# A change to a kernel

A Trainium2 kernel in raw Bass. Each change is traced through the code before it is run; then its result is given, and at the end why.

## The inputs

From the reference program:

~~~python
kernel_name = 'mk_decoder_preln_d1_seqx_r8_2d640b'
~~~

The reference program's inputs, by name, type and shape:

~~~text
x: float32 [8, 128, 512]
ctx_4096: float32 [8, 128, 512]
L0_attn_w_q: float32 [512, 4096]
L0_attn_w_k: float32 [512, 1024]
L0_attn_w_v: float32 [512, 1024]
L0_attn_w_o: float32 [4096, 512]
L0_ffn_gate_qweight: int32 [64, 1376]
L0_ffn_gate_scales: float16 [4, 1376]
L0_ffn_gate_zeros: int32 [4, 172]
L0_ffn_up_qweight: int32 [64, 1376]
L0_ffn_up_scales: float16 [4, 1376]
L0_ffn_up_zeros: int32 [4, 172]
L0_ffn_down_qweight: int32 [172, 512]
L0_ffn_down_scales: float16 [11, 512]
L0_ffn_down_zeros: int32 [11, 64]
~~~

## The kernel

This version passes the check below. Parts that the changes do not touch are left out, as marked.

~~~python
from contextlib import ExitStack
import numpy as np
import concourse.bass as bass
from concourse import mybir
ALU = mybir.AluOpType
ACT = mybir.ActivationFunctionType
AX_X = mybir.AxisListType.X
F32 = mybir.dt.float32
F32R = mybir.dt.float32r
F16 = mybir.dt.float16
I32 = mybir.dt.int32
I8 = mybir.dt.int8
P = 128
EPS = 1e-5
MASKED = -1e30
NIBBLES = 8
PRIME = 2
def decoder_kernel(nc, x, ctx_in, ctx_turned, w_q, w_k, w_v, w_o,
                   gate_q, gate_s, gate_z, up_q, up_s, up_z, down_q, down_s, down_z, out):
    NB, S, H = x.shape
    T = NB * S
    HC = H // P
    NG = w_k.shape[1] // P
    HG = w_q.shape[1] // w_k.shape[1]
    HALF = 512
    NH = T // HALF
    BH = HALF // S
    INTER = gate_q.shape[1]
    NT = (INTER + P - 1) // P
    SCALE = float(P) ** -0.5
    assert S == P and H == HALF and NH == 2 and HG == 4 and NG % 2 == 0
    HBLK = ["k", "v"] + [f"q{j}" for j in range(HG)]
    BLOCKS = [(u, 1) for u in HBLK] + [(u, 0) for u in HBLK]
    NBLK = len(BLOCKS)
    FILL = {0: [0], 1: [1, 2], 2: [3, 4], 3: [5], 4: [6], 5: [7], 6: [8], 7: [9], 8: [10], 10: [11]}
    TURN_V = {1: (1, 0, 4), 2: (1, 4, 9), 3: (1, 9, 13), 4: (1, 13, 16), 8: (0, 0, 4), 9: (0, 4, 10), 10: (0, 10, 16)}
    SPLIT_V = {5: 1, 11: 0}
    UNPACK = {0: 1, 9: 2, 10: 3}
    TURN, PV, OUT, ADD = 1, 2, 3, 4
    SLOTS = NB + OUT
    LAST_FILL = {0: [0, 1], 1: [2, 3], 2: [4], 3: [5]}
    LAST_TURN_V = 1
    LAST_SLOTS = NB + 1
    AT_NORM2, AT_SIM, AT_NORM3 = 3, 4, 6
    EARLY = 4
    STRIPS = 2 * HC + (NT + 1) // 2
    STEPS = 2
    STRIP_LOADS = 16 * 2
    QUAD = 32
    WORDS = 8
    assert STRIPS == 2 * (NG - 1) and 2 * H <= INTER and INTER % (2 * NIBBLES) == 0
    RING_GU, RING_D, RING_I, LAG = 4, 3, 3, 2
    SPLIT = {0: ["o0", "o1"], 1: ["o2", "o3"], 2: ["k"], 3: ["v"], 4: ["q0"], 5: ["q1"], 6: ["q2"], 7: ["q3"]}
    FIRST_UNITS = len(HBLK)
    UNITS = len(HBLK) + HG
    FIRST_DVE = (1, 3)
    WARM_FIRST, WARM_NEXT = 15, {0: 6, 3: 4}
    with ExitStack() as stack:
        def sem(name):
            return stack.enter_context(nc.semaphore(name))
        def allocator(scope):
            return lambda name, shape, dt=F32: scope.enter_context(nc.sbuf_tensor(name, shape, dt))
        sb = allocator(stack)
        xacc = sb("xacc", [P, NB, H])
        xn = sb("xn", [P, 2, H])
        ident = sb("ident", [P, P])
# ... lines 67 to 100 left out
        psum = stack.enter_context(nc.psum_tensor("psum", [P, 8, HALF], F32))
        BK_S, BK_T, BK_PV, BK_O, BK_VT, BK_PROJ = 0, 2, 4, 6, 1, (3, 5)
        BK_XT, BK_XS, BK_XC, BK_FT = BK_VT, 7, 3, 5
        zeros_gu = nc.dram_tensor("zeros_gu", [2, z_rows[0], WORDS * NIBBLES], I32)
        zeros_d = nc.dram_tensor("zeros_d", [z_rows[1], WORDS * NIBBLES], I32)
        unpacked_w = nc.dram_tensor("unpacked_w", [STRIPS, P, INTER], F32)
        with ExitStack() as scope:
# ... lines 108 to 124 left out
            vt = sb("vt", [P, 2, HALF])
            v_raw = sb("v_raw", [P, BH, P])
            v_hi = sb("v_hi", [P, NB, P], F32R)
            v_lo = sb("v_lo", [P, NB, P], F32R)
            probs = sb("probs", [P, 2, HG, P])
            pt = sb("pt", [P, HG, P])
            pt_hi = sb("pt_hi", [P, HG, P], F32R)
            pt_lo = sb("pt_lo", [P, HG, P], F32R)
            at_hi = sb("at_hi", [P, 2, HG, P], F32R)
            at_lo = sb("at_lo", [P, 2, HG, P], F32R)
# ... lines 135 to 182 left out
        v_turned = sem("v_turned")
        vt_hi = sem("vt_hi")
        vt_lo = sem("vt_lo")
        score_done = sem("score_done")
        masked = sem("masked")
# ... lines 188 to 190 left out
        prob_ready = sem("prob_ready")
        pt_turned = sem("pt_turned")
        pt_done = sem("pt_done")
        pthi_ready = sem("pthi_ready")
        ptlo_ready = sem("ptlo_ready")
        pv_done = sem("pv_done")
        athi_ready = sem("athi_ready")
# ... lines 198 to 235 left out
        FIRST_BLOCKS = len(HBLK)
        CTX_BLOCKS = NG * NBLK
        LAST = NG - 1
        ATT = NG * NB
        TILE_LOADS = 16 * 2
        GU = 2 * HC
        GU_AT = (0, 1, 2, 3, 5, 6, 8, 9)
        D_AT = (4, 10, 7, 11)
        ACT_AT = (0, 1, 4, 7)
        LAST_WINDOW = NT + LAG - 2
        def gu_at(n, k):
            return GU_AT[k] if n >= LAG else k if n else GU + k
        def d_at(c, j):
            return D_AT[j] if c + LAG < NT else j
        def length(n):
            return GU * (n < NT) + GU * (n == 0) + HC * (n >= LAG)
        def part_count(n, k):
            return sum(length(i) for i in range(n)) + k + 1
        def by_act(n, k):
            if n >= LAG:
                return k in (ACT_AT if n < NT - 1 else ACT_AT + (D_AT[HC - 1],) if n < NT else (0,))
            return k in ((0, 1, GU, GU + 1) if n == 0 else (0, 1))
        def copied(n, k):
            mine = by_act(n, k)
            count = sum(by_act(i, j) == mine for i in range(n + 1) for j in range(length(i) if i < n else k + 1))
            return act_out if mine else dve_out, count
        def part_ahead(n, k):
            return (n, k - HC) if k >= HC else (n - 1, k - HC + length(n - 1))
        LATE = BH + 1
        def out_bank(g, u):
            return BK_T if g is not LAST and u % 2 else BK_O
        def third_bank(b):
            return BK_XT if b >= LATE and b % 2 else BK_FT
        def part(w, k):
            return psum[0:w, 2 * (k % HC):2 * (k % HC) + NH, :].rearrange("p a b -> p (a b)")
        SUMS_BEFORE = 2 * (NT - LAG - 1)
        Y_POOL = (3, 6)
        FIRST_TURN = (BK_T, BK_VT, BK_PV, BK_O, BK_T, BK_VT, BK_T, BK_VT)
        def first_xn(b):
            return probs[:, 0].rearrange("p a b -> p (a b)") if b == BH - 1 else xn[:, b % 2, :]
        def weight(unit, raw=False):
            kind, j = unit[0], int(unit[1:] or 0)
            if raw:
                return {"k": lambda: wk_raw[:], "v": lambda: wv_raw[:],
                        "q": lambda: wq_raw[:, :, j * P:(j + 1) * P], "o": lambda: wo_raw[:, j]}[kind]()
            return {"k": lambda: (wk_hi[:], wk_lo[:]), "v": lambda: (wv_hi[:], wv_lo[:]),
                    "q": lambda: (wq_hi[:, j], wq_lo[:, j]), "o": lambda: (wo_hi[:, j], wo_lo[:, j])}[kind]()
        def width(n):
            return min(P, INTER - n * P)
        block = stack.enter_context(nc.Block())
        @block.sync
        def _(sp):
# ... lines 288 to 313 left out
            def load_strip(i):
                r = i % 2
                for q, _, rows, at, to, n in strip_parts(i):
                    sp.dma_start(u_q[0:rows, r, to:to + n],
                                 q[:, at:at + n].unsqueeze(1).to_broadcast([rows // NIBBLES, NIBBLES, n])
                                 ).then_inc(ld_u[r], 16)
            def load_zeros(i):
                for _, z, rows, at, to, n in strip_parts(i):
                    sp.dma_start(u_zn[0:rows, to:to + n], z[:, at:at + n].to_broadcast([rows, n])).then_inc(ld_zn, 16)
            def store_strip(i):
                n = INTER if i < 2 * HC else 2 * H
                sp.dma_start(unpacked_w[i, :, 0:n], u_q[:, i % 2, 0:n].bitcast(F32)).then_inc(st_u[i % 2], 16)
            def load_gate_up(n):
                c0, w = n * P, width(n)
                for m in range(2):
                    sp.dma_start(gw[:, n % RING_GU, m, :, 0:w].bitcast(F32),
                                 unpacked_w[m * HC:(m + 1) * HC, :, c0:c0 + w].rearrange("c p n -> p c n")
                                 ).then_inc(ld_gu[n % RING_GU], 16)
            def load_down(c):
                w = width(c)
                sp.dma_start(dw[0:w, c % RING_D, :].bitcast(F32),
                             unpacked_w[2 * HC + c // 2, 0:w, (c % 2) * H:(c % 2 + 1) * H]).then_inc(ld_d[c % RING_D], 16)
# ... lines 336 to 355 left out
            load_zeros(0)
            for g in range(NG):
                before = g * UNITS + (0 if g == 0 else HG)
                if g + 1 < NG:
                    sp.wait_ge(w_lo, before + 1)
                    load_w("k", g + 1)
# ... lines 362 to 404 left out
        def _(pe):
            for s in (score_done, pt_done, pv_done, o_done):
                pe.sem_inc(s, PRIME)
            def passes(dst, a_hi, a_lo, b_hi, b_lo, start, stop):
                pe.matmul(dst, a_hi, b_hi, start=start, stop=False)
                pe.matmul(dst, a_hi, b_lo, start=False, stop=False)
                return pe.matmul(dst, a_lo, b_hi, start=False, stop=stop)
            def turn_tile(bank, src):
                for c in range(HC):
                    mm = pe.transpose(psum[:, bank, c * P:(c + 1) * P], src[:, c * P:(c + 1) * P], ident[:])
                return mm
            def project(unit, n, bank):
                hi, lo = weight(unit)
                cols = slice(n * HALF, (n + 1) * HALF)
                for c in range(HC):
                    mm = passes(psum[:, bank, :], hi[:, c, :], lo[:, c, :], xt_hi[:, c, cols],
                                xt_lo[:, c, cols], c == 0, c == HC - 1)
                mm.then_inc(proj_done, 1)
            def turn_v(n):
                for k in range(BH):
                    mm = pe.transpose(psum[:, BK_VT, k * P:(k + 1) * P], vt[:, n, k * P:(k + 1) * P], ident[:])
                mm.then_inc(vt_done, 1)
            def warm(n):
                for _ in range(n):
                    pe.matmul(psum[:, BK_S, 0:P], ident[:], ident[:], start=True, stop=True)
# ... lines 430 to 437 left out
            def project_first(unit, bank):
                hi, lo = weight(unit)
                cols = slice(0, HALF)
                pe.wait_ge(w_hi, 1)
                pe.wait_ge(ln_hi[0], BH - 1)
# ... lines 443 to 467 left out
            def out_heads(g, u):
                step = g * NB
                pe.wait_ge(atlo_ready, step + u + 1 + PRIME)
                pe.wait_ge(w_lo, g * UNITS + FIRST_UNITS + HG)
                pe.wait_ge(o_added, step + u + PRIME - (g is not LAST))
                for j in range(HG):
                    mm = passes(psum[:, out_bank(g, u), :], at_hi[:, u % 2, j, :], at_lo[:, u % 2, j, :],
                                wo_hi[:, j, :], wo_lo[:, j, :], j == 0, j == HG - 1)
                mm.then_inc(o_done, 1)
            def cross_scores(b):
                if 0 <= b < NB:
                    pe.wait_ge(ln_hi[1], b + 1)
                    pe.wait_ge(ld_cxt, 16 * 2)
                    if b >= 1:
                        pe.wait_ge(xs_exp, b)
                    for c in range(HC):
                        mm = pe.matmul(psum[:, BK_XS, 0:P], query_t[:, b % 2, c, :],
                                       cxt[:, c, b * P:(b + 1) * P], start=(c == 0), stop=(c == HC - 1))
                    mm.then_inc(xs_done, 1)
            def turn_queries(b):
                if 0 <= b < NB:
                    pe.wait_ge(ln_ready[1], b + 1)
                    if b >= 1:
                        pe.wait_ge(ln_hi[1], b)
                    else:
                        pe.wait_ge(vt_lo, NG * NH)
                    turn_tile(BK_XT, xn[:, b % 2, :]).then_inc(ln_turned[1], 1)
            def cross_output(b):
                if 0 <= b < NB:
                    pe.wait_ge(xs_prob, b + 1)
                    pe.wait_ge(ld_cx, 16)
                    if b == 0:
                        pe.wait_ge(proj_out, CTX_BLOCKS)
                    else:
                        pe.wait_ge(x_added, b)
                    pe.matmul(psum[:, BK_XC, :], xprobs[:, b % 2, :], cx[:, b, :],
                              start=True, stop=True).then_inc(xc_done, 1)
            def turn_third(b):
                if 0 <= b < NB:
                    pe.wait_ge(ln_ready[2], b + 1)
                    if b >= LATE:
                        pe.wait_ge(ln_lo[2], b - 1)
                        pe.wait_ge(ln_hi[1], NB)
                    elif b >= 1:
                        pe.wait_ge(ln_lo[2], b)
                    else:
                        pe.wait_ge(proj_out, CTX_BLOCKS)
                    turn_tile(third_bank(b), xm[:, b % 2, :]).then_inc(ln_turned[2], 1)
            def scores(g, t):
                step, blocks = g * NB, g * NBLK + FIRST_BLOCKS
                pe.wait_ge(masked, step + t + PRIME)
                pe.wait_ge(proj_out, blocks + (0 if t < BH else len(HBLK)))
                for j in range(HG):
                    mm = pe.matmul(psum[:, BK_S, j * P:(j + 1) * P],
                                   qt[:, j, t * P:(t + 1) * P], kt[:, t * P:(t + 1) * P],
                                   start=True, stop=True)
                mm.then_inc(score_done, 1)
            def turn_values(g, n):
                pe.wait_ge(proj_out, g * NBLK + FIRST_BLOCKS + BLOCKS.index(("v", n)) + 1)
                pe.wait_ge(vt_lo, g * NH + (2 - n))
                turn_v(n)
            def fill(g, i):
                blocks = g * NBLK + FIRST_BLOCKS
                unit, n = BLOCKS[i]
                k = HBLK.index(unit)
                pe.wait_ge(w_lo, g * UNITS + (k + 1 if n == 1 else FIRST_UNITS + HG + k + 1))
                pe.wait_ge(proj_out, blocks + i - 1)
                project(unit, n, BK_PROJ[i % 2])
            def values(g, u):
                step = g * NB
                pe.wait_ge(ptlo_ready, step + u + 1 + PRIME)
                pe.wait_ge(vt_lo, g * NH + (1 if u < BH else 2))
                pe.wait_ge(atlo_ready, step + u + PRIME)
                passes(psum[:, BK_PV, :], v_hi[:, u, :], v_lo[:, u, :],
                       pt_hi[:].rearrange("p a b -> p (a b)"), pt_lo[:].rearrange("p a b -> p (a b)"),
                       True, True).then_inc(pv_done, 1)
            def group(g):
                for t in range(SLOTS):
                    if t < NB:
                        scores(g, t)
                    for i in FILL.get(t, ()):
                        fill(g, i)
                    if t == NB + 1:
                        out_heads(g, t - OUT)
                    if PV <= t < NB + PV:
                        values(g, t - PV)
                    if t >= OUT and t != NB + 1:
                        out_heads(g, t - OUT)
            def last_group():
                step = LAST * NB
                for t in range(LAST_SLOTS):
                    if t < NB:
                        scores(LAST, t)
                    if t >= 1:
                        u = t - 1
                        if u == 0:
                            pe.wait_ge(o_added, step + PRIME)
                        pe.wait_ge(prob_ready, step + u + 1)
                        pe.wait_ge(ptlo_ready, step + u + PRIME)
                        for j in range(HG):
                            mm = pe.transpose(psum[:, BK_T, j * P:(j + 1) * P], probs[:, u % 2, j, :], ident[:])
                        mm.then_inc(pt_done, 1)
                    if t == LAST_TURN_V:
                        turn_values(LAST, 1)
                    for i in LAST_FILL.get(t, ()):
                        fill(LAST, i)
                    cross_scores(t - AT_SIM)
                    if t >= EARLY:
                        out_heads(LAST, t - 2)
                    if t >= 1:
                        values(LAST, t - 1)
                    if 2 <= t < EARLY:
                        out_heads(LAST, t - 2)
                    turn_third(t - AT_NORM3)
                    turn_queries(t - AT_NORM2)
                    cross_output(t - AT_SIM)
            with pe.Fori(0, LAST) as g:
                group(g)
            last_group()
            def part_free(n, k):
                if (n, k) >= (0, HC):
                    done, count = copied(*part_ahead(n, k))
                    pe.wait_ge(done, count)
            def gate_up_half(n, c, m, k, h):
                w, r = width(n), n % RING_GU
                cols = slice(h * HALF, (h + 1) * HALF)
                dst = psum[0:w, 2 * (k % HC) + h, :]
                pe.matmul(dst, gw[:, r, m, c, 0:w], ft_hi[:, c, cols], start=True, stop=False)
                return pe.matmul(dst, gw[:, r, m, c, 0:w], ft_lo[:, c, cols], start=False, stop=True)
            def gate_up(n, c, m):
                k = gu_at(n, 2 * c + m)
                if c == 0 and m == 0:
                    pe.wait_ge(ld_gu[n % RING_GU], (n // RING_GU + 1) * TILE_LOADS)
                part_free(n, k)
                for h in range(NH):
                    mm = gate_up_half(n, c, m, k, h)
                mm.then_inc(part_done, 1)
            def first_half(k, h):
                if k >= HC:
                    done, count = copied(0, h * GU + k - HC)
                    pe.wait_ge(done, count)
                gate_up_half(0, k // 2, k % 2, k, h).then_inc(part_done, 1)
            def down_half(c, j, h, bank):
                w, r, i = width(c), c % RING_D, c % RING_I
                cols = slice(h * HALF, (h + 1) * HALF)
                weights = dw[0:w, r, j * P:(j + 1) * P]
                pe.matmul(psum[:, bank, :], weights, int_hi[0:w, i, cols], start=True, stop=False)
                return pe.matmul(psum[:, bank, :], weights, int_lo[0:w, i, cols], start=False, stop=True)
            def down(c, j):
# ... lines 617 to 620 left out
                part_free(c + LAG, k)
                for h in range(NH):
                    mm = down_half(c, j, h, 2 * (k % HC) + h)
                mm.then_inc(part_done, 1)
# ... lines 625 to 633 left out
            pe.wait_ge(ln_lo[2], BH)
            pe.wait_ge(o_added, ATT + PRIME)
            pe.wait_ge(ld_gu[0], TILE_LOADS)
            first_half(0, 0)
# ... lines 638 to 672 left out
            pe.wait_ge(intlo_ready, NT)
            for h in range(NH):
                for j in range(HC):
                    bank = h * HC + j
# ... lines 677 to 688 left out
        def _(act):
            def split_first(unit):
                act.copy(weight(unit)[0], weight(unit, raw=True)).then_inc(w_hi, 1)
            def tile_first(b, k, hi, bank):
                act.wait_ge(ln_turned[k], b + 1)
                act.copy(hi[:, :, b * P:(b + 1) * P],
                         psum[:, bank, :].rearrange("p (c t) -> p c t", c=HC)).then_inc(ln_hi[k], 1)
            def project_out(unit, n, bank):
                cols = slice(n * HALF, (n + 1) * HALF)
                dst = vt[:, n] if unit == "v" else kt[:, cols] if unit == "k" else qt[:, int(unit[1:]), cols]
                if unit[0] == "q":
                    act.mul(dst, psum[:, bank, :], SCALE).then_inc(proj_out, 1)
                else:
                    act.copy(dst, psum[:, bank, :]).then_inc(proj_out, 1)
            def v_first(n):
                act.copy(v_hi[:, n * BH:(n + 1) * BH, :],
                         psum[:, BK_VT, :].rearrange("p (a b) -> p a b", a=BH)).then_inc(vt_hi, 1)
            def first_unit(i):
                act.wait_ge(ld_w[HBLK[i][0]], 16)
                split_first(HBLK[i])
            def normalise(b, k, dst):
                act.wait_ge(rstd_ready[k], b + 1)
                if b >= 2:
                    act.wait_ge(ln_turned[k], b - 1)
                act.activation(dst[:, b % 2, :], xacc[:, b, :], ACT.Identity, bias=shift[:, b:b + 1],
                               scale=rstd[:, b:b + 1]).then_inc(ln_ready[k], 1)
            def first_out(i):
                act.wait_ge(proj_done, i + 1)
                project_out(HBLK[i], 0, BK_PROJ[i % 2])
            def first_tile(b):
                tile_first(b, 0, xt_hi, FIRST_TURN[b])
            def first_norm(b):
                act.wait_ge(first_shift, b // 2 + 1 if b < BH else b - 1)
                if b >= 2:
                    act.wait_ge(ln_turned[0], b - 1)
                act.activation(first_xn(b), xacc[:, b, :], ACT.Identity, bias=shift[:, b:b + 1],
                               scale=rstd[:, b:b + 1]).then_inc(first_act, 1)
# ... lines 726 to 751 left out
            def second_norm(b):
                if 0 <= b < NB:
                    normalise(b, 1, xn)
            def third_norm(b):
                if 0 <= b < NB:
                    normalise(b, 2, xm)
            def queries_out(b):
                if 0 <= b < NB:
                    act.wait_ge(ln_turned[1], b + 1)
                    if b >= 2:
                        act.wait_ge(xs_done, b - 1)
                    act.mul(query_t[:, b % 2], psum[:, BK_XT, :].rearrange("p (c t) -> p c t", c=HC),
                            SCALE).then_inc(ln_hi[1], 1)
            def third(b):
                if 0 <= b < NB:
                    tile_first(b, 2, ft_hi, third_bank(b))
            def exponentials(g, t):
                act.wait_ge(neg_ready, g * NB + t + 1)
                for j in range(HG):
                    e = act.activation(probs[:, t % 2, j, :], probs[:, t % 2, j, :], ACT.Exp,
                                       bias=negmax[:, t % 2, j:j + 1],
                                       accum_out=rowsum[:, t % 2, j:j + 1])
                e.then_inc(exp_done, 1)
            def values_first(g, n):
                act.wait_ge(vt_done, 3 - n)
                act.wait_ge(pv_done, g * NB + (0 if n == 1 else BH) + PRIME)
                v_first(n)
            def values_rounded(g, n):
                act.wait_ge(v_turned, g * NH + (2 - n))
                act.wait_ge(pv_done, g * NB + (0 if n == 1 else BH) + PRIME)
                act.copy(v_hi[:, n * BH:(n + 1) * BH, :], v_raw[:]).then_inc(vt_hi, 1)
            def fill_out(g, i):
                unit, n = BLOCKS[i]
                act.wait_ge(proj_done, g * NBLK + FIRST_BLOCKS + i + 1)
                if unit == "v":
                    act.wait_ge(vt_done, 1)
                    act.wait_ge(v_turned, g * NH)
                else:
                    act.wait_ge(score_done, g * NB + (0 if n == 1 else BH) + PRIME)
                project_out(unit, n, BK_PROJ[i % 2])
            def heads_first(g, u):
                act.wait_ge(pv_done, g * NB + u + 1 + PRIME)
                act.wait_ge(o_done, g * NB + u - 1 + PRIME)
                act.copy(at_hi[:, u % 2], psum[:, BK_PV, :].rearrange("p (a b) -> p a b", a=HG)
                         ).then_inc(athi_ready, 1)
            def split_out(g, unit):
                if unit == "o0":
                    act.wait_ge(ld_w["o"], g * 16 + 16)
                    act.wait_ge(o_done, g * NB + PRIME)
                split_first(unit)
            def split_next(g, unit):
                act.wait_ge(ld_w[unit[0]], g * 16 + 32)
                act.wait_ge(proj_done, g * NBLK + FIRST_BLOCKS + BLOCKS.index((unit, 1)) + 1)
                split_first(unit)
            def group(g):
                step = g * NB
                for t in range(SLOTS + 1):
                    if t in SPLIT_V:
                        values_rounded(g, SPLIT_V[t])
                    if t < NB:
                        exponentials(g, t)
                    for i in FILL.get(t, ()):
                        fill_out(g, i)
                    if PV <= t < NB + PV:
                        heads_first(g, t - PV)
                    if TURN <= t < NB + TURN:
                        u = t - TURN
                        act.wait_ge(pt_turned, step + u + 1)
                        act.wait_ge(pv_done, step + u + PRIME)
                        act.copy(pt_hi[:], pt[:]).then_inc(pthi_ready, 1)
                    for unit in SPLIT.get(t, ()):
                        if unit[0] == "o":
                            split_out(g, unit)
                        else:
                            split_next(g, unit)
            def last_group():
                step = LAST * NB
                for t in range(LAST_SLOTS):
                    if t >= 1:
                        u = t - 1
                        act.wait_ge(pt_done, u + 1 + PRIME)
                        act.wait_ge(pv_done, step + u + PRIME)
                        act.copy(pt_hi[:], psum[:, BK_T, :].rearrange("p (a b) -> p a b", a=HG)
                                 ).then_inc(pthi_ready, 1)
                    third_norm(t - AT_NORM3)
                    if t < NB:
                        exponentials(LAST, t)
                    if t == LAST_TURN_V:
                        values_first(LAST, 1)
                    for i in LAST_FILL.get(t, ()):
                        fill_out(LAST, i)
                    if t >= EARLY:
                        cross_exp(t - AT_SIM)
                        second_norm(t - AT_NORM2)
                    if t >= 1:
                        heads_first(LAST, t - 1)
                    if t < EARLY:
                        second_norm(t - AT_NORM2)
                    third(t - AT_NORM3)
                    queries_out(t - AT_NORM2)
                    for unit in SPLIT.get(t, ()):
                        if unit[0] == "o":
                            split_out(LAST, unit)
            with act.Fori(0, LAST) as g:
                group(g)
            last_group()
            def first_first(m, h):
                cols = slice(h * HALF, (h + 1) * HALF)
                act.wait_ge(part_done, h * GU + m + 1)
                act.mul((f_g, f_u)[m][:, 0, cols], psum[:, 2 * m + h, :], gu_s[:, m, 0, 0:1]).then_inc(act_out, 1)
            third_norm(3)
            second_norm(6)
            queries_out(6)
# ... lines 865 to 883 left out
            def part_first(n, m, dst):
                w = width(n)
                act.wait_ge(part_done, part_count(n, m))
                act.mul(dst[0:w, n % 2], part(w, m), gu_s[0:w, m, n, 0:1]).then_inc(act_out, 1)
            def inner_first(n):
                w = width(n)
                act.wait_ge(int_ready, n + 1)
                if n >= RING_I:
                    act.wait_ge(part_done, part_count(n - RING_I + LAG, length(n - RING_I + LAG) - 1))
                act.copy(int_hi[0:w, n % RING_I], f_u[0:w, n % 2]).then_inc(inthi_ready, 1)
            def down_part(c, j):
                k = d_at(c, j)
                act.wait_ge(part_done, part_count(c + LAG, k))
                if c == NT - LAG - 1 and j == HC - 1:
                    act.wait_ge(o_summed, SUMS_BEFORE)
                elif c >= 2:
                    act.wait_ge(o_summed, 2 * (c - 2) + j // 2 + 1)
                act.mul(o_sum[:, j] if c == 0 else o_part[:, j // 2], part(P, k),
                        d_s[:, j, c:c + 1]).then_inc(act_out, 1)
            for n in range(NT + LAG - 1):
# ... lines 904 to 916 left out
                if n < NT:
# ... lines 918 to 920 left out
                    act.activation(f_g[0:w, n % 2], f_g[0:w, n % 2], ACT.Silu).then_inc(silu_ready, 1)
            for h in range(NH):
                act.wait_ge(last_done, h * HC + 1)
                act.wait_ge(o_summed, SUMS_BEFORE + 1)
                act.mul(o_part[:, 1, h * HALF:(h + 1) * HALF], psum[:, h * HC, :],
                        d_s[:, 0, NT - 1:NT]).then_inc(last_part, 1)
            act.wait_ge(last_done, NH * HC)
            act.wait_ge(o_summed, SUMS_BEFORE + 2)
            act.mul(o_part[:, 0, HALF:T], psum[:, NH * HC - 1, :], d_s[:, HC - 1, NT - 1:NT]).then_inc(last_part, 1)
            for i, b in enumerate(Y_POOL):
                act.wait_ge(y_turned, b + 1)
                act.copy(y_part[:, i], psum[:, b, :].bitcast(F16)[:, 0:H]).then_inc(y_copied, 1)
        @block.gpsimd
        def _(pool):
# ... lines 935 to 946 left out
            def after(ins):
                steps[0] += 1
                ins.then_inc(rstd_step, 1)
                pool.wait_ge(rstd_step, steps[0])
# ... lines 951 to 970 left out
                after(pool.tensor_scalar(r, n, 1.5, r, ALU.add, ALU.mult))
                pool.tensor_scalar(shift[:, b:b + 1], meanvar[:, b, 0:1], r, -1.0, ALU.mult,
                                   ALU.mult).then_inc(first_shift, 1)
            def first_pow(b):
                pool.wait_ge(first_eps, b + 1)
                pool.tensor_tensor(rstd[:, b:b + 1], vareps[:, b:b + 1], halfneg[:], ALU.pow).then_inc(first_power, 1)
            def split_second(unit, count):
                hi, lo = weight(unit)
                pool.wait_ge(w_hi, count)
                pool.tensor_tensor(lo, weight(unit, raw=True), hi.bitcast(F32), ALU.subtract).then_inc(w_lo, 1)
            first_deviation(0)
            for b in range(1, BH):
                first_pow(b)
            pool.wait_ge(first_dve, BH // 2)
            split_second(HBLK[0], 1)
            split_second(HBLK[1], 2)
            for i in range(BH):
                first_pow(BH + i)
                split_second(HBLK[2 + i], 3 + i)
            def normalise(g, t):
                pool.wait_ge(inv_ready, g * NB + t + 1)
                pool.tensor_tensor(probs[:, t % 2], probs[:, t % 2],
                                   rowinv[:, t % 2, :].unsqueeze(2).to_broadcast([P, HG, P]),
                                   ALU.mult).then_inc(prob_ready, 1)
            def group(g):
                n = 0
                for t in range(SLOTS + 1):
                    if t in SPLIT_V:
                        half = slice(SPLIT_V[t] * BH, (SPLIT_V[t] + 1) * BH)
                        pool.wait_ge(vt_hi, g * NH + (3 - SPLIT_V[t]))
                        pool.tensor_tensor(v_lo[:, half, :], v_raw[:], v_hi[:, half, :].bitcast(F32),
                                           ALU.subtract).then_inc(vt_lo, 1)
                    if t < NB:
                        normalise(g, t)
                    if TURN <= t < NB + TURN:
                        pool.wait_ge(pthi_ready, g * NB + t - TURN + 1)
                        pool.tensor_tensor(pt_lo[:], pt[:], pt_hi[:].bitcast(F32), ALU.subtract).then_inc(ptlo_ready, 1)
                    for unit in SPLIT.get(t, ()):
                        n += 1
                        split_second(unit, g * UNITS + FIRST_UNITS + n)
            def last_group():
                n = 0
                for t in range(LAST_SLOTS):
                    if t < NB:
                        normalise(LAST, t)
                    for unit in SPLIT.get(t, ()):
                        if unit[0] == "o":
                            n += 1
                            split_second(unit, LAST * UNITS + FIRST_UNITS + n)
                    cross(t)
            def cross(t):
                b = t - AT_NORM3 + 1
                if 0 <= b < NB:
                    inverse_deviation(b, 2)
                b = t - AT_NORM2 + 1
                if 0 <= b < NB:
                    inverse_deviation(b, 1)
            with pool.Fori(0, LAST) as g:
                group(g)
            last_group()
            inverse_deviation(7, 1)
            for b in range(4, NB):
                inverse_deviation(b, 2)
            def inner(n):
                w = width(n)
                done, count = copied(n, gu_at(n, GU - 1))
                pool.wait_ge(done, count)
                pool.wait_ge(silu_ready, n + 1)
                pool.tensor_tensor(f_u[0:w, n % 2], f_g[0:w, n % 2], f_u[0:w, n % 2], ALU.mult).then_inc(int_ready, 1)
            def inner_second(n):
                w = width(n)
                pool.wait_ge(inthi_ready, n + 1)
                pool.tensor_tensor(int_lo[0:w, n % RING_I], f_u[0:w, n % 2], int_hi[0:w, n % RING_I].bitcast(F32),
                                   ALU.subtract).then_inc(intlo_ready, 1)
            def down_sum(c, j):
                done, count = copied(c + LAG, d_at(c, j))
                pool.wait_ge(done, count)
                if j % 2:
                    done, count = copied(c + LAG - 1, d_at(c - 1, j))
                    pool.wait_ge(done, count)
                elif c >= 2:
                    pool.wait_ge(o_summed, 2 * (c - 2) + j // 2 + 1)
                pool.tensor_tensor(o_sum[:, j], o_part[:, j // 2], o_sum[:, j], ALU.add).then_inc(o_summed, 1)
# ... lines 1054 to 1064 left out
            down_sum(NT - LAG, 0)
            for h in range(NH):
                cols = slice(h * HALF, (h + 1) * HALF)
                pool.wait_ge(last_part, h + 1)
                pool.wait_ge(o_summed, SUMS_BEFORE + 2)
                pool.tensor_tensor(o16[:, 0, cols], o_part[:, 1, cols], o_sum[:, 0, cols],
                                   ALU.add).then_inc(last_pool, 1)
            pool.wait_ge(last_part, NH + 1)
            done, count = copied(LAST_WINDOW, HC - 1)
            pool.wait_ge(done, count)
# ... lines 1075 to 1080 left out
        def _(dve):
            for s in (masked, ptlo_ready, atlo_ready, o_added):
                dve.sem_inc(s, PRIME)
            steps = [0]
            def after(ins):
                steps[0] += 1
                ins.then_inc(stat_step, 1)
                dve.wait_ge(stat_step, steps[0])
            def count(b, k):
                after(dve.bn_stats(stats[:, b, :], xacc[:, b, :]))
                dve.bn_aggr(meanvar[:, b, :], stats[:, b, :]).then_inc(var_ready[k], 1)
            def tile_second(b, k, hi, lo, bank):
                if k == 0 and b == BH - 1:
                    dve.wait_ge(first_hi, 1)
                else:
                    dve.wait_ge(ln_hi[k], b if k == 0 and b >= BH else b + 1)
                cols = slice(b * P, (b + 1) * P)
                dve.tensor_tensor(lo[:, :, cols], psum[:, bank, :].rearrange("p (c t) -> p c t", c=HC),
                                  hi[:, :, cols].bitcast(F32), ALU.subtract).then_inc(ln_lo[k], 1)
            squares = {}
            def first_count(b):
                r = slice(b, b + 1)
                dve.wait_ge(ld_x[b], 16)
                after(dve.bn_stats(stats[:, b, :], xacc[:, b, :]))
# ... lines 1105 to 1107 left out
            def first_halves(b, n):
                dve.tensor_scalar(newton[:, b:b + n], meanvar[:, b:b + n, 1], EPS, -0.5, ALU.add,
                                  ALU.mult).then_inc(first_half, 1)
            def first_square(b):
                r, n = rstd[:, b:b + 1], newton[:, b:b + 1]
                dve.wait_ge(first_half, max(1, b - BH + 2))
                dve.wait_ge(first_power, b + 1)
                dve.tensor_scalar(n, n, r, r, ALU.mult, ALU.mult).then_inc(first_step, 1)
            def first_inverse(b):
                r, n = rstd[:, b:b + 1], newton[:, b:b + 1]
                dve.wait_ge(first_step, b)
                dve.tensor_scalar(r, n, 1.5, r, ALU.add, ALU.mult).then_inc(first_rstd, 1)
            def first_bias(b):
                dve.wait_ge(first_rstd, b)
                dve.tensor_scalar(shift[:, b:b + 1], meanvar[:, b, 0:1], rstd[:, b:b + 1], -1.0, ALU.mult,
                                  ALU.mult).then_inc(first_shift, 1)
            def first_norm(b):
                dve.wait_ge(first_rstd, b)
                dve.tensor_scalar(first_xn(b), xacc[:, b, :], meanvar[:, b, 0:1], rstd[:, b:b + 1],
                                  ALU.subtract, ALU.mult).then_inc(first_dve, 1)
            def first_second(b):
                tile_second(b, 0, xt_hi, xt_lo, FIRST_TURN[b])
            def first_deviation(b):
                first_square(b)
                first_inverse(b)
                first_bias(b)
# ... lines 1134 to 1176 left out
            def v_second(n):
                dve.tensor_tensor(v_lo[:, n * BH:(n + 1) * BH, :],
                                  psum[:, BK_VT, :].rearrange("p (a b) -> p a b", a=BH),
                                  v_hi[:, n * BH:(n + 1) * BH, :].bitcast(F32),
                                  ALU.subtract).then_inc(vt_lo, 1)
            dve.wait_ge(vt_hi, 1)
            v_second(0)
            def cross_max(b):
                if 0 <= b < NB:
                    r = slice(b % 2, b % 2 + 1)
                    dve.wait_ge(xs_done, b + 1)
                    dve.tensor_reduce(xneg[:, r], psum[:, BK_XS, 0:P], AX_X, ALU.max, negate=True).then_inc(xs_neg, 1)
            def cross_inverse(b):
                if 0 <= b < NB:
                    r = slice(b % 2, b % 2 + 1)
                    dve.wait_ge(xs_exp, b + 1)
                    dve.reciprocal(xinv[:, r], xsum[:, r]).then_inc(xs_inv, 1)
# ... lines 1194 to 1196 left out
            def third_second(b):
                if 0 <= b < NB:
                    tile_second(b, 2, ft_hi, ft_lo, third_bank(b))
            def add_heads(g, u):
                dve.wait_ge(o_done, g * NB + u + 1 + PRIME)
                dve.tensor_tensor(xacc[:, u, :], psum[:, out_bank(g, u), :], xacc[:, u, :],
                                  ALU.add).then_inc(o_added, 1)
            def turn_probs(g, t):
                dve.wait_ge(prob_ready, g * NB + t + 1)
                dve.wait_ge(ptlo_ready, g * NB + t + PRIME)
                for i in range(P // QUAD):
                    for j in range(i + 1):
                        queries, keys = slice(i * QUAD, (i + 1) * QUAD), slice(j * QUAD, (j + 1) * QUAD)
                        turned = dve.transpose(pt[keys, :, queries], probs[queries, t % 2, :, keys])
                turned.then_inc(pt_turned, 1)
            def turn_values(g, n, first, last):
                if first == 0:
                    dve.wait_ge(proj_out, g * NBLK + FIRST_BLOCKS + BLOCKS.index(("v", n)) + 1)
                    dve.wait_ge(vt_lo, g * NH + (2 - n))
                for k in range(first, last):
                    i, j = divmod(k, P // QUAD)
                    heads, keys = slice(i * QUAD, (i + 1) * QUAD), slice(j * QUAD, (j + 1) * QUAD)
                    turned = dve.transpose(v_raw[keys, :, heads],
                                           vt[heads, n, :].rearrange("p (a b) -> p a b", a=BH)[:, :, keys])
                if last == (P // QUAD) ** 2:
                    turned.then_inc(v_turned, 1)
            def unpack_step(g, i):
# ... lines 1224 to 1229 left out
                else:
                    dve.wait_ge(unpacked, g * (2 * STEPS) + i)
                    dve.wait_ge(ld_zn, g * (2 * STRIP_LOADS) + (r + 1) * STRIP_LOADS)
                    dve.scalar_tensor_tensor(q.bitcast(F32R), q, -1.0, u_zn[:], ALU.add, ALU.subtract).then_inc(unpacked, 1)
            def cross_add(b):
                if 0 <= b < NB:
                    dve.wait_ge(xc_done, b + 1)
                    dve.tensor_tensor(xacc[:, b, :], psum[:, BK_XC, :], xacc[:, b, :],
                                      ALU.add).then_inc(x_added, 1)
            def cross_count(b):
                if 0 <= b < NB:
                    dve.wait_ge(x_added, b + 1)
                    count(b, 2)
            def heads_count(g, u):
                dve.wait_ge(o_added, g * NB + u + 1 + PRIME)
                count(u, 1)
            def scales():
                dve.wait_ge(ld_s, 16 * 3)
                dve.tensor_copy(gu_s[:], gu_s16[:]).then_inc(scales_ready, 1)
                dve.tensor_copy(d_s[:], d_s16[:]).then_inc(scales_ready, 1)
                dve.tensor_copy(ident16[:], ident[:]).then_inc(scales_ready, 1)
            def mask(g, t):
                step, r = g * NB, t % 2
                dve.wait_ge(score_done, step + t + 1 + PRIME)
                dve.tensor_tensor(probs[:, r], psum[:, BK_S, :].rearrange("p (a b) -> p a b", a=HG),
                                  causal[:].unsqueeze(1).to_broadcast([P, HG, P]),
                                  ALU.add).then_inc(masked, 1)
                dve.wait_ge(masked, step + t + 1 + PRIME)
                dve.tensor_reduce(negmax[:, r, :], probs[:, r], AX_X, ALU.max,
                                  negate=True).then_inc(neg_ready, 1)
            def inverse(g, t):
                dve.wait_ge(exp_done, g * NB + t + 1)
                dve.reciprocal(rowinv[:, t % 2, :], rowsum[:, t % 2, :]).then_inc(inv_ready, 1)
            def heads_second(g, u):
                dve.wait_ge(athi_ready, g * NB + u + 1)
                dve.tensor_tensor(at_lo[:, u % 2], psum[:, BK_PV, :].rearrange("p (a b) -> p a b", a=HG),
                                  at_hi[:, u % 2].bitcast(F32), ALU.subtract).then_inc(atlo_ready, 1)
            def values_second(g, n):
                dve.wait_ge(vt_hi, g * NH + (3 - n))
                v_second(n)
            def group(g):
                for t in range(SLOTS + 1):
                    if t >= ADD:
                        add_heads(g, t - ADD)
                    if t < NB:
                        if t >= 2:
                            dve.wait_ge(pt_turned, g * NB + t - 1)
                        mask(g, t)
                    if TURN <= t < NB + TURN:
                        turn_probs(g, t - TURN)
                    if t == 0:
                        unpack_step(g, 0)
                    if t < NB:
                        inverse(g, t)
                    if PV <= t < NB + 1:
                        heads_second(g, t - PV)
                    if t == NB + PV:
                        heads_second(g, NB - 1)
                    if t in UNPACK:
                        unpack_step(g, UNPACK[t])
                    if t in TURN_V:
                        turn_values(g, *TURN_V[t])
            def last_group():
                step = LAST * NB
                for t in range(LAST_SLOTS):
                    if t < NB:
                        dve.wait_ge(pt_done, t - 1 + PRIME)
                        mask(LAST, t)
                    if t >= 1:
                        u = t - 1
                        dve.wait_ge(pthi_ready, step + u + 1)
                        dve.tensor_tensor(pt_lo[:], psum[:, BK_T, :].rearrange("p (a b) -> p a b", a=HG),
                                          pt_hi[:].bitcast(F32), ALU.subtract).then_inc(ptlo_ready, 1)
                    cross_max(t - AT_SIM)
                    if 3 <= t < EARLY:
                        add_heads(LAST, t - 3)
                    if t < NB:
                        inverse(LAST, t)
                    cross_inverse(t - AT_SIM)
                    if t > AT_SIM:
                        cross_add(t - AT_SIM - 1)
                        cross_count(t - AT_SIM - 1)
                    if t == EARLY - 1:
                        heads_count(LAST, t - 3)
                    if t >= EARLY:
                        add_heads(LAST, t - 2)
                        if t < NB:
                            heads_count(LAST, t - 2)
                    if t == LAST_TURN_V:
                        values_second(LAST, 1)
                    if t >= 1:
                        heads_second(LAST, t - 1)
                    if t == EARLY:
                        scales()
                    if t == EARLY - 1:
                        add_heads(LAST, t - 2)
                        heads_count(LAST, t - 2)
                    if t == NB:
                        heads_count(LAST, t - 2)
                    third_second(t - AT_NORM3)
            dve.memset(pt[:], 0.0).then_inc(consts_dve, 1)
            dve.wait_ge(consts_dve, 2)
            with dve.Fori(0, LAST) as g:
                group(g)
            last_group()
            def first_add(c, m, h):
                k = 2 * c + m
                cols = slice(h * HALF, (h + 1) * HALF)
                dst = (f_g, f_u)[m][:, 0, cols]
                dve.wait_ge(part_done, h * GU + k + 1)
                done, count = copied(0, h * GU + k - 2)
                dve.wait_ge(done, count)
                dve.scalar_tensor_tensor(dst, psum[:, 2 * (k % HC) + h, :], gu_s[:, m, 0, c:c + 1], dst,
                                         ALU.mult, ALU.add).then_inc(dve_out, 1)
# ... lines 1344 to 1412 left out
            dve.tensor_tensor(int_lo[0:w, n % RING_I], f_u[0:w, n % 2], int_hi[0:w, n % RING_I].bitcast(F32),
                              ALU.subtract).then_inc(intlo_ready, 1)
            for j in range(1, HC):
                down_add(NT - LAG, j)
            def last_sums(h, js):
                cols = slice(h * HALF, (h + 1) * HALF)
                for j in js:
                    dve.wait_ge(last_done, h * HC + j + 1)
# ... lines 1421 to 1424 left out
            def last_adds(h):
                for b in range(h * BH, (h + 1) * BH):
                    if b not in Y_POOL:
                        dve.wait_ge(y_turned, b + 1)
                        dve.tensor_tensor(xacc[:, b, :], psum[:, b, :].bitcast(F16)[:, 0:H], xacc[:, b, :],
                                          ALU.add).then_inc(y_dve, 1)
# ... lines 1431 to 1434 left out
def columns(a):
    rows, n = a.shape
    a = np.pad(a, ((0, 0), (0, -n % P)))
    return a.reshape(rows, -1, P).transpose(2, 1, 0)
_INS = ["x", "ctx_4096", "ctx_turned", "L0_attn_w_q", "L0_attn_w_k", "L0_attn_w_v", "L0_attn_w_o",
# ... lines 1440 to 1442 left out
def kernel(**inputs):
# ... lines 1444 to 1447 left out
    for name in _INS:
# ... lines 1449 to 1457 left out
        args.append(nc.dram_tensor(f"in_{name}", a.shape, mybir.dt.from_np(a.dtype), kind="ExternalInput").ap())
    shape = inputs["x"].shape
    args.append(nc.dram_tensor("out_0", shape, F32, kind="ExternalOutput").ap())
# ... lines 1461 to 1464 left out
~~~

## The check

Each version is built for the chip and then run in the instruction-level simulator with its race detector on. The run must end, and the outputs must be finite and agree with the reference within bounds. A version can fail by a data race, a semaphore race, a deadlock, NaN or inf, wrong values, a read of memory that it has not written, or a refusal by the build. The simulator fills memory that was never written with NaN and refuses most reads of bytes that still belong to an earlier tile.

## Change 1, to the kernel above

~~~diff
--- before.py
+++ after.py
@@ -39,7 +39,9 @@
     TURN, PV, OUT, ADD = 1, 2, 3, 4
     SLOTS = NB + OUT
     LAST_FILL = {0: [0, 1], 1: [2, 3], 2: [4], 3: [5]}
-    LAST_TURN_V = 1
+    LAST_BLOCKS = 2
+    LAST_TURN_V = {1: (0, 5), 2: (5, 10), 3: (10, 16)}
+    LAST_SPLIT_V = 4
     LAST_SLOTS = NB + 1
     AT_NORM2, AT_SIM, AT_NORM3 = 3, 4, 6
     EARLY = 4
@@ -558,25 +560,23 @@
                 for t in range(LAST_SLOTS):
                     if t < NB:
                         scores(LAST, t)
-                    if t >= 1:
+                    if t > LAST_BLOCKS:
                         u = t - 1
-                        if u == 0:
+                        if u == LAST_BLOCKS:
                             pe.wait_ge(o_added, step + PRIME)
                         pe.wait_ge(prob_ready, step + u + 1)
                         pe.wait_ge(ptlo_ready, step + u + PRIME)
                         for j in range(HG):
                             mm = pe.transpose(psum[:, BK_T, j * P:(j + 1) * P], probs[:, u % 2, j, :], ident[:])
                         mm.then_inc(pt_done, 1)
-                    if t == LAST_TURN_V:
-                        turn_values(LAST, 1)
                     for i in LAST_FILL.get(t, ()):
                         fill(LAST, i)
                     cross_scores(t - AT_SIM)
-                    if t >= EARLY:
+                    if t >= EARLY or t == 2:
                         out_heads(LAST, t - 2)
                     if t >= 1:
                         values(LAST, t - 1)
-                    if 2 <= t < EARLY:
+                    if 2 < t < EARLY:
                         out_heads(LAST, t - 2)
                     turn_third(t - AT_NORM3)
                     turn_queries(t - AT_NORM2)
@@ -829,15 +829,18 @@
                 for t in range(LAST_SLOTS):
                     if t >= 1:
                         u = t - 1
-                        act.wait_ge(pt_done, u + 1 + PRIME)
+                        if u < LAST_BLOCKS:
+                            act.wait_ge(pt_turned, step + u + 1)
+                        else:
+                            act.wait_ge(pt_done, u - LAST_BLOCKS + 1 + PRIME)
                         act.wait_ge(pv_done, step + u + PRIME)
-                        act.copy(pt_hi[:], psum[:, BK_T, :].rearrange("p (a b) -> p a b", a=HG)
-                                 ).then_inc(pthi_ready, 1)
+                        act.copy(pt_hi[:], pt[:] if u < LAST_BLOCKS else
+                                 psum[:, BK_T, :].rearrange("p (a b) -> p a b", a=HG)).then_inc(pthi_ready, 1)
+                    if t == LAST_SPLIT_V:
+                        values_rounded(LAST, 1)
                     third_norm(t - AT_NORM3)
                     if t < NB:
                         exponentials(LAST, t)
-                    if t == LAST_TURN_V:
-                        values_first(LAST, 1)
                     for i in LAST_FILL.get(t, ()):
                         fill_out(LAST, i)
                     if t >= EARLY:
@@ -992,25 +995,33 @@
                 pool.tensor_tensor(probs[:, t % 2], probs[:, t % 2],
                                    rowinv[:, t % 2, :].unsqueeze(2).to_broadcast([P, HG, P]),
                                    ALU.mult).then_inc(prob_ready, 1)
+            def values_second(g, n):
+                half = slice(n * BH, (n + 1) * BH)
+                pool.wait_ge(vt_hi, g * NH + (3 - n))
+                pool.tensor_tensor(v_lo[:, half, :], v_raw[:], v_hi[:, half, :].bitcast(F32),
+                                   ALU.subtract).then_inc(vt_lo, 1)
+            def probs_second(g, u):
+                pool.wait_ge(pthi_ready, g * NB + u + 1)
+                pool.tensor_tensor(pt_lo[:], pt[:], pt_hi[:].bitcast(F32), ALU.subtract).then_inc(ptlo_ready, 1)
             def group(g):
                 n = 0
                 for t in range(SLOTS + 1):
                     if t in SPLIT_V:
-                        half = slice(SPLIT_V[t] * BH, (SPLIT_V[t] + 1) * BH)
-                        pool.wait_ge(vt_hi, g * NH + (3 - SPLIT_V[t]))
-                        pool.tensor_tensor(v_lo[:, half, :], v_raw[:], v_hi[:, half, :].bitcast(F32),
-                                           ALU.subtract).then_inc(vt_lo, 1)
+                        values_second(g, SPLIT_V[t])
                     if t < NB:
                         normalise(g, t)
                     if TURN <= t < NB + TURN:
-                        pool.wait_ge(pthi_ready, g * NB + t - TURN + 1)
-                        pool.tensor_tensor(pt_lo[:], pt[:], pt_hi[:].bitcast(F32), ALU.subtract).then_inc(ptlo_ready, 1)
+                        probs_second(g, t - TURN)
                     for unit in SPLIT.get(t, ()):
                         n += 1
                         split_second(unit, g * UNITS + FIRST_UNITS + n)
             def last_group():
                 n = 0
                 for t in range(LAST_SLOTS):
+                    if 1 <= t <= LAST_BLOCKS:
+                        probs_second(LAST, t - 1)
+                    if t == LAST_SPLIT_V:
+                        values_second(LAST, 1)
                     if t < NB:
                         normalise(LAST, t)
                     for unit in SPLIT.get(t, ()):
@@ -1293,9 +1304,14 @@
                 step = LAST * NB
                 for t in range(LAST_SLOTS):
                     if t < NB:
-                        dve.wait_ge(pt_done, t - 1 + PRIME)
+                        if 2 <= t < LAST_BLOCKS + 2:
+                            dve.wait_ge(pt_turned, step + t - 1)
+                        elif t >= LAST_BLOCKS + 2:
+                            dve.wait_ge(pt_done, t - 1 - LAST_BLOCKS + PRIME)
                         mask(LAST, t)
-                    if t >= 1:
+                    if t in LAST_TURN_V:
+                        turn_values(LAST, 1, *LAST_TURN_V[t])
+                    if t > LAST_BLOCKS:
                         u = t - 1
                         dve.wait_ge(pthi_ready, step + u + 1)
                         dve.tensor_tensor(pt_lo[:], psum[:, BK_T, :].rearrange("p (a b) -> p a b", a=HG),
@@ -1315,8 +1331,8 @@
                         add_heads(LAST, t - 2)
                         if t < NB:
                             heads_count(LAST, t - 2)
-                    if t == LAST_TURN_V:
-                        values_second(LAST, 1)
+                    if t < LAST_BLOCKS:
+                        turn_probs(LAST, t)
                     if t >= 1:
                         heads_second(LAST, t - 1)
                     if t == EARLY:
~~~

### Trace

1. The hunks in order.
- Constants: `LAST_BLOCKS = 2`; `LAST_TURN_V` becomes a dict of ranges for t = 1, 2, 3; `LAST_SPLIT_V = 4`.
- PE `last_group`: the transposes into `BK_T` run only for u ≥ 2; `turn_values(LAST, 1)` is gone; `out_heads` of t = 2 moves ahead of `values`.
- Act `last_group`: `pt_hi` comes from `pt` for u = 0, 1 with waits on `pt_turned`, and later `pt_done` counts shift by 2. `values_first` at t = 1 becomes `values_rounded` at t = 4.
- Pool: two helpers are factored out. `last_group` gains `probs_second` at t = 1, 2 and `values_second` at t = 4.
- DVE: mask waits change, `turn_values` is spread over t = 1..3, `pt_lo` is only for t ≥ 3, `turn_probs` runs at t = 0, 1, and `values_second` is removed.

2. Sizes: NH = 2 and S = 128 give T = 1024, NB = 8, BH = 4, `LAST_SLOTS` = 9, and NG*NH = LAST*NH + 2. Write step = LAST*8.

3. Are the `probs` slots free for each mask? At t = 0, 1 there is no wait. The previous readers are DVE transposes 6 and 7 of the group before. That group's later `heads_second` of block 7 waits on `athi_ready`, which descends through `pv_done`, `ptlo_ready` and `pthi_ready` from `pt_turned`, so those transposes are complete. At t = 2, 3 the wait is `pt_turned` step+1, step+2, for blocks 0 and 1. At t = 4 it is `pt_done` ≥ 1+PRIME, the first PE transpose, block 2; at t = 7 it is 4+PRIME, block 5. The counts match.

4. Does the handoff through `pt` run? At t = 0 DVE does `mask`, `inverse`, then `turn_probs(LAST, 0)`, which waits `prob_ready` step+1. Pool gives that after `inv_ready`, which DVE has already issued. Act at t = 1 waits `pt_turned` step+1, copies `pt_hi`, and Pool writes `pt_lo`. DVE's `turn_probs(LAST, 1)` waits `ptlo_ready` step+1+PRIME, so it cannot overwrite `pt` too early. Act at t = 2 waits `pv_done` step+1+PRIME before rewriting `pt_hi`. This section makes progress.

5. `ptlo_ready` is incremented by Pool for u = 0, 1 and by DVE from u = 2. Can the two mix? PE's transpose of block 2 waits `ptlo_ready` step+2+PRIME; `pt_done`, `pthi_ready` and DVE's `pt_lo` follow from it. The Pool increments come first.

6. The moved `out_heads(LAST, 0)` at t = 2 waits `atlo_ready` step+1+PRIME, from DVE's `heads_second(LAST, 0)` at t = 1, and `w_lo` for the four o units, split at t = 0, 1. Neither depends on `values(LAST, 1)`, so the reorder on PE is harmless.

7. V data. DVE `turn_values(LAST, 1, 0, 5)` waits `vt_lo` ≥ LAST*NH+1: the one DVE `v_second(0)` plus two Pool increments per looped group. It finishes at t = 3, range 10..16, raising `v_turned` to LAST*NH+1. Act's `values_rounded(LAST, 1)` waits for exactly that, and sits at t = 4. Pool's `values_second(LAST, 1)` at t = 4 waits `vt_hi` ≥ LAST*NH+2 and then brings `vt_lo` to LAST*NH+2. PE `values` needs that value first for u = 4, at t = 5. For that reader alone the timing is fine.

8. Who else waits for the last `vt_lo`? The untouched `turn_queries` has, for b = 0, `pe.wait_ge(vt_lo, NG * NH)`, guarding bank 1 (`BK_XT` = `BK_VT`). PE calls `turn_queries(t - AT_NORM2)` with `AT_NORM2` = 3, so b = 0 comes at t = 3, one trip earlier than the new split. In the version before, act's `values_first` and DVE's `values_second` at t = 1 satisfied it. Now it needs LAST*NH+2 while the semaphore holds LAST*NH+1.

9. Can act reach its t = 4 while PE stands there? Act's t = 3 trip: `pt_hi` from `pt_done` 1+PRIME (PE did this early in t = 3); `exponentials(LAST, 3)`; `fill_out(LAST, 5)`; `heads_first(LAST, 2)`, fed by PE `values(LAST, 2)`, which precedes `turn_queries`; `second_norm(0)`; then `queries_out(t - AT_NORM2)`, again b = 0. That begins with `act.wait_ge(ln_turned[1], b + 1)`, that is ≥ 1. The printed producer of `ln_turned[1]` is `turn_tile(BK_XT, ...).then_inc(ln_turned[1], 1)` inside the very `turn_queries(0)` that PE has not passed.

10. The cycle therefore is:
- PE, t = 3: `turn_queries(0)` waits `vt_lo` = LAST*NH+2.
- Pool, t = 4: `values_second(LAST, 1)` gives it, after `vt_hi` = LAST*NH+2.
- Act, t = 4: `values_rounded(LAST, 1)` gives that, but stands behind `queries_out(0)` of t = 3 in act's stream.
- `queries_out(0)` waits `ln_turned[1]` ≥ 1, which PE gives only after its wait.

Act's queue is strict FIFO, as the Trainium skill's PSUM page states for ScalarE, VectorE and GpSimdE, and its waits stand in the instruction stream, so nothing moves `values_rounded` ahead.

11. Could another increment rescue the count? Printed `vt_lo` increments are the initial `v_second(0)`, Pool's two per looped group, and the single late one. The base of 1 agrees with `turn_values` waiting `g * NH + (2 - n)`, which is 1 for g = 0, n = 1. DVE's `values_second` call, formerly at t = 1, is the one removed. `cross_exp` and `inverse_deviation` are partly left out, but neither can complete the blocked waits without `vt_hi` rising first.

12. Remaining places: DVE's `transpose` calls use the same shapes and operands as in the looped group; `v_hi`'s upper half is free by `pv_done` step+PRIME, since blocks 4..7 of the prior group are done. No earlier race or illegal operand shows in the printed lines.

13. Weighing: the data orders through `pt`, `probs` and `v_raw` close. The certain fault on every schedule is the four-way circular wait in the last group: PE and act stop at t = 3, and Pool cannot complete `values_second` at t = 4. The forecast is a deadlock, met before any output is finished.

Verdict before the run: it deadlocks (chance of passing: 3 in 100).

### Result

The version deadlocked.

~~~text
DeadlockException: Deadlock detected!
simulate(): machine quiescent with 38 timeline(s) still parked — deadlock:
  core 0 I-1104: parked on SemWait { wait: SyncWait { sync_type: semaphore, id: 153, ant_name: Some("vt_lo"), wait_mode: sem_ge_imm, wait_value: Some(16), wait_reg: None }, receive_overhead_ns: 29 }
  core 0 I-246: parked on SemWait { wait: SyncWait { sync_type: semaphore, id: 194, ant_name: Some("part_done"), wait_mode: sem_ge_imm, wait_value: Some(16), wait_reg: None }, receive_overhead_ns: 0 }
  core 0 I-2559: parked on SemWait { wait: SyncWait { sync_type: semaphore, id: 138, ant_name: Some("ln_turned1"), wait_mode: sem_ge_imm, wait_value: Some(1), wait_reg: None }, receive_overhead_ns: 8 }
  core 0 I-3097: parked on SemWait { wait: SyncWait { sync_type: semaphore, id: 152, ant_name: Some("vt_hi"), wait_mode: sem_ge_imm, wait_value: Some(16), wait_reg: None }, receive_overhead_ns: 35 }
[cut]
~~~

## Trying a fix

Steps 8 to 10 found it: I-1104 is PE's `vt_lo` 16, I-2559 act's `ln_turned1` 1, I-3097 Pool's `vt_hi` 16. Bank 1 has no last-group V turn now, so `turn_queries(0)` needs only count 15, which `values(LAST, 0)` already awaited.

~~~diff
--- before.py
+++ after.py
@@ -493,5 +493,5 @@
                         pe.wait_ge(ln_hi[1], b)
                     else:
-                        pe.wait_ge(vt_lo, NG * NH)
+                        pe.wait_ge(vt_lo, LAST * NH + 1)
                     turn_tile(BK_XT, xn[:, b % 2, :]).then_inc(ln_turned[1], 1)
             def cross_output(b):
~~~

Count 15 includes DVE's `v_second(0)`, the last printed reader of bank 1, so the transpose stays ordered after it. PE can then release act, whose `values_rounded` feeds Pool's 16th increment before `values` of block 4. The risk is a left-out wait on `vt_done` or `pt_done`, whose totals fell, or a buffer reused on the old timing. The printed counts close, so a pass is likely. Chance of passing: 84 in 100.

The patched version passed the check.

The pass confirms that the lowered count in `turn_queries` ends the cycle and cures the fault; the patched version was not run on a chip. PE already held `vt_lo` 15, so no order is added and nothing of change 1 is given up. "needs only count 15" is too high: by the printed lines count 1, from `v_second(0)`, frees bank 1. `LAST_SPLIT_V = 3` is another place to mend, not run here.

## Why change 1 failed

The rule, from the code: no engine may wait for an increment that lies behind a signal which that engine gives only after the wait. Before the change, `values_first` and `values_second` at t = 1 came ahead of the guard at t = 3. A chip would hang too: the Trainium skill's hang page lists unsatisfiable semaphore waits as a cause.

The trace in hindsight. Steps 8 to 10 decided it, and the message bears out each wait. One slip: step 13 says "four-way circular wait"; the cycle has three engines, PE, Pool and act, and three parked waits. The recounts hold: 1 + 14 = 15 `vt_lo` increments before the late one, `values` for u = 4 at t = 5, and the fourth `pt_done` of the last group for block 5. Step 11 set aside the partly left-out `cross_exp` and `inverse_deviation`; the result shows that neither rescued the count. The deadlock left the data-order claims of steps 3 to 6 open past t = 3; the pass of the patched version, which leaves those lines alone, supports them.

To carry over. When a change moves the producer of a semaphore's last count to a later trip, list every wait on that count, including guards in untouched helpers, and check that no engine on the way to the producer needs a signal which the waiter gives only after that wait.
